# A change to a kernel

A Trainium2 kernel in raw Bass. Each change is traced through the code before it is run; then its result is given, and at the end why.

## The inputs

From the reference program:

~~~python
kernel_name = 'mk_seq_preln_d2_jaxref_r8_ba61b9'
~~~

The reference program's inputs, by name, type and shape:

~~~text
L0_attn_x: float32 [4, 1024, 128]
L0_attn_wq: float32 [128, 128]
L0_attn_bq: float32 [128]
L0_attn_wk: float32 [128, 128]
L0_attn_bk: float32 [128]
L0_attn_wv: float32 [128, 128]
L0_attn_bv: float32 [128]
L0_attn_wo: float32 [128, 128]
L0_attn_bo: float32 [128]
L0_ffn_Wqkv: float32 [6, 128, 3072]
L0_ffn_q_scale: float32 [6, 64]
L0_ffn_k_scale: float32 [6, 64]
L0_ffn_Wo: float32 [6, 1024, 128]
L0_ffn_ln_g: float32 [6, 128]
L0_ffn_ln_b: float32 [6, 128]
L0_ffn_W1: float32 [6, 128, 682]
L0_ffn_b1: float32 [6, 682]
L0_ffn_W2: float32 [6, 341, 128]
L0_ffn_b2: float32 [6, 128]
L1_attn_W_Q: float32 [128, 128]
L1_attn_W_K: float32 [128, 128]
L1_attn_W_V: float32 [128, 128]
L1_attn_W_O: float32 [128, 128]
L1_ffn_g1: float32 [128]
L1_ffn_g2: float32 [128]
L1_ffn_Wq: float32 [128, 128]
L1_ffn_Wkc: float32 [32, 128]
L1_ffn_Wvc: float32 [32, 128]
L1_ffn_Wo: float32 [128, 128]
L1_ffn_Wr: float32 [8, 128]
L1_ffn_expert_bias: float32 [8]
L1_ffn_sW1: float32 [128, 128]
L1_ffn_sW2: float32 [128, 128]
L1_ffn_sW3: float32 [128, 128]
L1_ffn_eW1: float32 [8, 128, 128]
L1_ffn_eW2: float32 [8, 128, 128]
L1_ffn_eW3: float32 [8, 128, 128]
~~~

## The kernel

This version passes the check below. Parts that the changes do not touch are left out, as marked.

~~~python
from collections import defaultdict
from contextlib import ExitStack
from itertools import cycle
import numpy as np
import concourse.bass as bass
from concourse import mybir
F32 = mybir.dt.float32
F32R = mybir.dt.float32r
BF16 = mybir.dt.bfloat16
U32 = mybir.dt.uint32
I32 = mybir.dt.int32
ACT = mybir.ActivationFunctionType
ALU = mybir.AluOpType
AX = mybir.AxisListType
P = 128
D = 128
BATCH, SEQ = 4, 1024
TILES = SEQ // P
NT = BATCH * TILES
BANK = 512
CHUNKS = SEQ // BANK
TPB = BANK // P
HEADS_PER_UNIT = 4
ROWS = P // HEADS_PER_UNIT
EPS_LN, EPS_RMS = 1e-5, 1e-6
PAUSE1, PAUSE2, CLOSED, ENDING, PREPARE = 2, 4, 3, 16, 24
MASKED = -1.0e30
DEPTH, LHEADS, LDIM, WINDOW = 6, 16, 64, 32
# ... lines 29 to 34 stand in the diff
ROUNDS, LAGS = 12, (0, 14, 23, 29)
FED_EVERY, OPENING_EVERY, PREPARING_EVERY = (3, 0), (4, 2), (6, 4)
FBLOCKS = [(k, min(P, FF - k)) for k in range(0, FF, P)]
DHEADS, DDIM = 4, 32
EXPERTS = 8
# ... lines 40 to 42 left out
        self.engine, self.passed = engine, {}
    def wait_ge(self, semaphore, value):
        if value > self.passed.get(semaphore.name, 0):
            self.passed[semaphore.name] = value
            self.engine.wait_ge(semaphore, value)
class Tally:
    def __init__(self, semaphore):
        self.semaphore, self.count = semaphore, 0
    def step(self):
        self.count += 1
        return self.semaphore, 1
    def now(self):
        return self.semaphore, self.count
# ... lines 56 to 62 left out
        self.banks = [psum[:, n, :] for n in range(8)]
        self.filled = [self.semaphore(f"bank{n}_filled") for n in range(8)]
        self.emptied = [self.semaphore(f"bank{n}_emptied") for n in range(8)]
        self.fills = [0] * 8
        self.chain = Tally(self.semaphore("vector_chain"))
# ... lines 68 to 74 left out
        self.mean_var = self.sb(scope, "mean_var", [2, TILES, 2])
        self.spread = self.sb(scope, "spread", [2, TILES, 2])
# ... lines 77 to 84 left out
    def sb(self, scope, name, shape, dt=F32):
        return scope.enter_context(self.nc.sbuf_tensor(name, [P] + list(shape), dt))
    def place(self, order, rings):
        number, slot, counts = {}, {}, {}
        for step in order:
# ... lines 90 to 105 left out
        loaded, ones_set, turned = (self.semaphore(n) for n in ("dma_constants", "ones_set", "constants_cast"))
# ... lines 107 to 123 left out
        e, q, chain, mo = self.nc.vector, self.vector, self.chain, self.moments[:, slot]
# ... lines 125 to 127 left out
    def norm_root(self, slot, rms=False):
        e, q, chain = self.nc.vector, self.vector, self.chain
# ... lines 130 to 142 left out
    def norm_apply(self, slot, src, dst, done, rms=False):
        e, q, chain = self.nc.vector, self.vector, self.chain
# ... lines 145 to 153 left out
    def inverse_root(self, dst, src, tmp, done=None):
        e, q, chain = self.nc.vector, self.vector, self.chain
# ... lines 156 to 177 left out
def bcast(ap, axis, n):
    shape = list(ap.shape)
    return ap.unsqueeze(axis).to_broadcast(shape[:axis] + [n] + shape[axis:])
def by_tile(bank):
    return bank.rearrange("p (t d) -> p t d", t=TPB)
GAP, LATE, PROBS, SIDE = 6, 3, 12, -1
# ... lines 184 to 187 left out
    at = {}
    def put(slot, *step):
        at.setdefault(slot, []).append(step)
# ... lines 191 to 226 left out
    for slot in sorted(at):
        order.extend(sorted(at[slot], key=lambda step: rank.get(step[0], 4)))
    return order
def mha_stage(chip, name, w_names, biases, rot, causal, local=None):
    nc, ins, x, ident, banks = chip.nc, chip.ins, chip.x, chip.ident, chip.banks
    filled, emptied = chip.filled, chip.emptied
    dim, scale = 8, float(1.0 / np.sqrt(np.float32(8)))
# ... lines 234 to 236 left out
    number, slot = chip.place(order, dict(
        first=cycle((0, 1, 2)), **{kind: singles for kind in ("second", "weights", "turn_x", "project", "turn_k", "turn_q1",
                                                           "turn_q2", "turn_back", "turn_o", "conclude")}))
# ... lines 240 to 245 left out
    sem = chip.semaphores(name, "dma_weights dma_bias cleared top_cleared normed rotated biased zeroed k_split q_split "
                                "v_copied rounded shifted valued finished dma_blocks blocks_cast")
    with ExitStack() as scope:
        sb = lambda label, shape, dt=F32: chip.sb(scope, f"{name}_{label}", shape, dt)
# ... lines 250 to 254 left out
        prob = [sb(f"prob{n}", [BANK]) for n in range(PROBS)]
        top2 = [sb(f"top2_{n}", [TILES, CHUNKS, HEADS_PER_UNIT]) for n in range(2)]
        top = sb("top", [TILES, HEADS_PER_UNIT])
        ot, o, rsum = sb("ot", [SEQ]), sb("o", [TILES, D]), sb("rsum", [TPB, HEADS_PER_UNIT])
        w_qkv, w_out, raw = sb("w_qkv", [3 * D]), sb("w_out", [D]), sb("raw", [4, D])
        bias = sb("bias", [4 * D]) if biases else None
# ... lines 261 to 296 left out
                at, projected = slot["project", 0, tiles.stop - 1]
# ... lines 298 to 367 left out
                        q.wait_ge(sem["shifted"], i + 1)
# ... lines 369 to 561 left out
                    q.wait_ge(sem["shifted"], i - 1)
# ... lines 563 to 579 left out
                    e.tensor_tensor(low, top[:, :, :], high.bitcast(F32), ALU.subtract).then_inc(sem["shifted"], 1)
# ... lines 581 to 610 left out
        def gpsimd_():
# ... lines 612 to 618 left out
            e.memset(qx[1][:, :, :, 3 * dim:ROWS].bitcast(F32), 0.0).then_inc(sem["cleared"], 1)
# ... lines 620 to 631 left out
            for step in order:
# ... lines 633 to 641 left out
                        q.wait_ge(sem["cleared"], 1)
# ... lines 643 to 646 left out
                if kind == "rotate":
# ... lines 648 to 663 left out
                    if i:
                        q.wait_ge(sem["cleared"], 1)
                        e.memset(qx[i % 2][:, :, :, 3 * dim:3 * dim + 2].bitcast(F32), 0.0).then_inc(sem["zeroed"], 1)
                    if biases:
                        q.wait_ge(sem["normed"], i + 1)
                        e.tensor_tensor(rows(i), rows(i), bcast(bias[:, 3 * D:4 * D], 1, TILES),
                                        ALU.add).then_inc(sem["biased"], 1)
# ... lines 671 to 674 left out
        gpsimd_()
        chip.meet()
PERIOD = 15.8
FF_BEGINS, FF_SLOTS, NORM_PARTS, LAST_PROJECT = 8, 3, 2 * TPB + 4, 3
NORM_BEGINS, NORM_STEP, APPLY_BEGINS, APPLY_STEP, BIAS_BEGINS = 2.0, 0.55, 2.0, 0.6, 6.0
MOVE_X, PLACE_X, MOVE_F, PLACE_F, SHIFT_CUT = 5.0, 12.0, 7.0, 16.5, 112
ROTS = 6
# ... lines 682 to 688 stand in the diff
EARLY = 2
INVERT_PARTS = len(PIECES["invert"])
NORM_ROOT = 2 * TPB + 1
REST = 0.7
FF_PIECES = dict(fill=(15.99, 20.10, 24.25), empty=(17.52, 21.35, 24.51))
def local_order():
    events = []
    stream = [(l, b, t) for l in range(DEPTH) for b in range(BATCH) for t in range(TILES)]
    number = {place: i for i, place in enumerate(stream)}
    def put(period, time, *step):
        events.append((PERIOD * period + time, len(events), step))
# ... lines 700 to 704 left out
    for k, (moved, placed, turned) in enumerate((((-8, 1), (-8, 1.1), (-8, 2)), ((-4, 1), (1, PLACE_X), (2, 16.0)))):
# ... lines 706 to 710 left out
            put(*turned, "rest", "turn_x", 0, k, c)
# ... lines 712 to 718 stand in the diff
        begin = 4 * TILES * l
        if l:
            put(begin - 4 * TILES + FF_BEGINS + 4, 0, "load", l)
        for c, time in enumerate(PIECES["project"]):
            put(begin - 1 if l else -8, time + 1.2, "part_qk", l, c)
            put(begin - 1 if l else -8, time + 1.9, "rest_qk", l, c)
# ... lines 725 to 730 left out
        for n, part in enumerate(parts):
# ... lines 732 to 756 left out
        for n, step in enumerate(fills):
# ... lines 758 to 768 left out
        self.chip, self.sem = chip, chip.semaphores("b", "dma_small dma_qk dma_vo dma_kept entered")
# ... lines 770 to 772 left out
        self.turned = both[:, 3 * SEQ:5 * SEQ].rearrange("p (t d) -> p t d", t=TILES)
# ... lines 774 to 776 left out
        self.w_raw, self.w_v, w_o, base, scale, self.gain, self.lift, b1 = (
            both[:, int(end) - size:int(end)] for end, size in zip(ends, sizes))
        self.w_o = w_o.rearrange("p (c d) -> p c d", c=PAIRS)
        self.base_table = base.rearrange("p (t k d) -> p t k d", t=TILES, k=4)
        self.qk_scale = scale.rearrange("p (n l d) -> p n l d", n=2, l=DEPTH)
# ... lines 782 to 792 left out
        with self.chip.nc.allow_non_contiguous_dma(reason="parameters by feature, a few thousand words"):
# ... lines 794 to 803 left out
        chip, x = self.chip, self.chip.x
        e, q, chain = chip.nc.vector, chip.vector, chip.chain
# ... lines 806 to 813 left out
def local_stage(chip, local):
    nc, ins, x, y, ident, banks = chip.nc, chip.ins, chip.x, chip.y, chip.ident, chip.banks
    filled, emptied = chip.filled, chip.emptied
    window_mask, opening_mask = (chip.masks[:, 2 * P + 2 * WINDOW * k:2 * P + 2 * WINDOW * (k + 1)] for k in range(2))
    order, stream, tile = local_order()
    single = dict(turn_x=6, turn_f=6, up=6, down=6, out=7)
    paired = dict(project=0, turn=2, turn_w=2, fold=2)
    slot, ending = {}, cycle((6, 0, 1))
    for step in order:
        kind = step[0]
        if kind in ("turn_f", "up", "down") and step[1:3] == (DEPTH - 1, BATCH - 1):
# ... lines 825 to 835 left out
        elif kind in paired or kind in single and (kind != "out" or step[2] == 0):
# ... lines 837 to 839 left out
    nth, steps_of = {}, defaultdict(list)
    for step in order:
        steps_of[step[0]].append(step)
        nth[step] = len(steps_of[step[0]])
    all_of = lambda kind, i: max(nth.get((kind, i, c), 0) for c in range(4))
    earlier = lambda step, back: steps_of[step[0]][nth[step] - 1 - back][1:] if nth[step] > back else None
    number_of = lambda l, b: BATCH * l + b
    half_of = lambda l, b, h: CHUNKS * (BATCH * l + b) + h
    early = [("turn_x", 0, b, c) for b in range(2) for c in range(CHUNKS)]
# ... lines 849 to 855 stand in the diff
        sb = lambda label, shape, dt=F32: chip.sb(scope, f"b_{label}", shape, dt)
        gain, lift, b1, qk_scale, base_table = local.gain, local.lift, local.b1, local.qk_scale, local.base_table
        b2 = sb("b2", [DEPTH, D])
        w_raw, up_raw = local.w_raw, local.w_raw[:, 0:2 * FF]
        w_qk = [sb(f"w_qk_{part}", [2 * INNER], F32R) for part in ("high", "low")]
        w1 = [sb(f"w1_{part}", [2 * FF], F32R) for part in ("high", "low")]
        w2 = [sb(f"w2_{n}", [len(FBLOCKS), D]) for n in range(2)]
        w_v, w_o = local.w_v, local.w_o
        w_vt = w_v[:, :].rearrange("p (a b) -> p a b", a=PAIRS)
        w_vo = [sb(f"w_vo{n}", [2 * PAIRS, D]) for n in range(2)]
        table = sb("table", [TILES, 4, LDIM])
        flat = x[:, :, :].rearrange("p t d -> p (t d)")
        part_of_x = [flat[:, BANK * n:BANK * (n + 1)] for n in range(8)]
        rot, prob = part_of_x[0:ROTS], [part.rearrange("p (s h k) -> p s h k", s=2, h=HPC) for part in part_of_x[ROTS:8]]
        square = [sb(f"square{n}", [BANK])[:, :] for n in range(2)]
        cross = [sb(f"cross{n}", [BANK])[:, :] for n in range(3)]
        norm = [sb(f"norm{n}", [2, 2 * LHEADS]) for n in range(2)]
        bounded = [sb(f"bounded{n}", [2 * LHEADS, 2]) for n in range(2)]
        xs_x, prev = ([sb(f"{label}{n}", [TILES, D]) for n in range(2)] for label in ("xs_x", "prev"))
        xs_f = sb("xs_f", [TILES, D])
        shifted = {what: sb(f"shifted_{what}", [TILES, D // 2]) for what in "xf"}
# ... lines 877 to 879 left out
        products = ((0, 0), (0, 1), (1, 0))
        q_t = [sb(f"q_t{n}", [PAIRS, P]) for n in range(2)]
        k_t, mixed = sb("k_t", [PAIRS, 3, P]), sb("mixed", [2 * PAIRS, P])
        prob_t = sb("prob_t", [2, 2 * PAIRS, WINDOW])
        stat = [sb(f"stat{n}", [3, HPC]) for n in range(4)]
        hidden = sb("hidden", [len(FBLOCKS), BANK])
        by_head = lambda a: a.rearrange("p (h d) -> p h d", h=HPC)
        per_head = lambda a: bcast(bcast(a, 1, 2), 3, WINDOW)
        batch = lambda b: slice(TILES * b, TILES * (b + 1))
        half_batch = lambda b, h: slice(TILES * b + TPB * h, TILES * b + TPB * (h + 1))
        xst_of = lambda l, b: xst[(BATCH * l + b) % 2]
        xs_of = lambda what, k: xs_x[k % 2] if what == "x" else xs_f
        def sync_():
# ... lines 893 to 895 left out
            for step in order:
                kind = step[0]
                if kind == "load" and step[1]:
                    l = step[1]
                    q.wait_ge(sem["parted_up"], l)
# ... lines 901 to 908 left out
                    q.wait_ge(sem["parted_qk"], 4 * (l + 1))
# ... lines 910 to 920 left out
                if kind == "move":
                    l, b, what = step[1:4]
                    if what == "f":
# ... lines 924 to 927 left out
                        tiles, heads_of = slice(lo, lo + TPB), slice(lo + 1, min(lo + TPB + 1, TILES))
                    else:
                        u, tiles, heads_of = number_of(l, b), slice(0, TILES), slice(1, TILES)
# ... lines 931 to 935 left out
                    half, to = kept_y[:, 1, batch(b), :], shifted[what]
                    q.wait_ge(sem["cleared"], 4)
                    q.wait_ge(sem[f"placed_{what}"], u)
                    for lo, hi in ((0, SHIFT_CUT), (SHIFT_CUT, P - 1)):
                        e.dma_start(to[lo + 1:hi + 1, tiles, :], half[lo:hi, tiles, :]).then_inc(sem[f"dma_{what}"], 16)
                    e.dma_start(to[0:1, heads_of, :], half[P - 1:P, heads_of.start - 1:heads_of.stop - 1, :]).then_inc(
                        sem[f"dma_{what}"], 16)
                if kind == "behind":
                    k = number_of(*step[1:])
                    before, now = prev[k % 2], xs_x[k % 2]
                    q.wait_ge(sem["placed_x"], k + 1)
                    e.dma_start(before[WINDOW:P, :, :], now[0:P - WINDOW, :, :]).then_inc(sem["dma_prev"], 16)
                    e.dma_start(before[0:WINDOW, 1:TILES, :], now[P - WINDOW:P, 0:TILES - 1, :]).then_inc(sem["dma_prev"], 16)
            for c in range(4):
# ... lines 950 to 955 stand in the diff
            started = set()
            for step in order:
                kind, i = step[0], step[1] if len(step) > 1 else None
                n, use = slot.get(step, (None, None))
                if kind == "project":
                    l, b, t = stream[i]
# ... lines 962 to 964 left out
                    q.wait_ge(sem["parted_qk"], 4 * l + c + 1)
# ... lines 966 to 969 left out
                    made.then_inc(filled[n], 1)
# ... lines 971 to 977 stand in the diff
                    made.then_inc(filled[n], 1)
                if kind == "score":
                    l, b, t = stream[i]
# ... lines 981 to 985 left out
                    for odd in range(2 if step[2] == 0 else 0):
                        n, use = slot["score", i, odd]
                        half = slice(LDIM * odd, LDIM * (odd + 1))
# ... lines 989 to 995 left out
                    for p in range(4 * step[2], 4 * step[2] + 4):
                        for w in range(WPT):
# ... lines 998 to 1005 left out
                            for lo, to in spans:
                                for odd in range(2):
                                    half = slice(LDIM * odd, LDIM * (odd + 1))
# ... lines 1009 to 1022 left out
                    q.wait_ge(sem["blocked"], all_of("block", i))
# ... lines 1024 to 1077 left out
                if kind == "up":
                    l, b, c, part, f = step[1:]
                    lo, size = FBLOCKS[f]
                    q.wait_ge(sem["parted_f"], half_of(l, b, c) + 1)
                    q.wait_ge(sem["parted_up"], l + 1)
# ... lines 1083 to 1087 left out
                if kind == "down":
# ... lines 1089 to 1094 left out
                        made = e.matmul(banks[n][:, 0:D], hidden[0:size, f, P * t:P * (t + 1)],
                                        w2[l % 2][0:size, f, :], start=f == 0, stop=f == len(FBLOCKS) - 1)
# ... lines 1097 to 1102 stand in the diff
                kind, i = step[0], step[1] if len(step) > 1 else None
                n, use = slot.get(step, (None, None))
                full = kind == "empty" or kind == "turn_x" and step in early
                if kind == "empty":
                    kind, step = step[1], step[1:]
                    i, (n, use) = step[1], slot.get(step, (None, None))
                if kind == "square":
                    r, before = nth[step] - 1, earlier(step, 2)
                    n, use = slot["project", i, step[2]]
                    q.wait_ge(filled[n], use)
# ... lines 1113 to 1122 stand in the diff
                    pairs = slice(4 * (c % 2), 4 * (c % 2) + 4)
                    by_pair = banks[n].rearrange("p (a q) -> p a q", a=4)
                    q.wait_ge(filled[n], use)
                    if i > 1:
                        for odd in range(2):
                            at, scored = slot["score", i - 2, odd]
# ... lines 1129 to 1131 left out
                if kind == "part_qk":
# ... lines 1133 to 1136 left out
                        at, projected = slot["project", tile[l - 1, BATCH - 1, TILES - 1], c]
                        q.wait_ge(filled[at], projected)
                    e.copy(w_qk[0][:, columns], w_raw[:, columns]).then_inc(sem["high_qk"], 1)
                if kind == "part_up":
# ... lines 1141 to 1144 left out
                        q.wait_ge(filled[at], ended)
# ... lines 1146 to 1155 stand in the diff
                    q.wait_ge(filled[n], use)
                    if i:
                        at, summed = slot["out", i - 1, 0]
                        q.wait_ge(filled[at], summed)
                    e.copy(mixed[:, :, WINDOW * w:WINDOW * (w + 1)],
                           banks[n].rearrange("p (h q) -> p h q", h=2 * PAIRS)).then_inc(emptied[n], 1)
                if kind == "turn_x" and full:
# ... lines 1163 to 1168 left out
                    e.copy(xst[k % 2][0][:, BANK * c:BANK * (c + 1)], banks[n]).then_inc(sem["high_x"], 1)
                if kind == "turn_f" and full:
# ... lines 1171 to 1173 left out
                    q.wait_ge(sem["parted_f"], u)
                    e.activation(xnt[:, :], banks[n], ACT.Identity, bias=lift[:, l:l + 1],
                                 scale=gain[:, l:l + 1]).then_inc(emptied[n], 1)
# ... lines 1177 to 1180 left out
                    e.copy(xnt_parts[0][:, :], xnt[:, :]).then_inc(sem["high_f"], 1)
                if kind == "up" and full and step[4]:
# ... lines 1183 to 1186 left out
                    if k:
                        before = ("down", (k - 1) // (CHUNKS * BATCH), (k - 1) // CHUNKS % BATCH, (k - 1) % CHUNKS, TPB - 1)
                        at, ended = slot[before]
# ... lines 1190 to 1201 stand in the diff
                    q.wait_ge(sem["rooted"], half_of(l, b, t // TPB) + 1)
                    e.activation(xs_f[:, t, :], xs_f[:, t, :], ACT.Identity, bias=chip.spread[:, k % 2, t, 0:1],
                                 scale=chip.spread[:, k % 2, t, 1:2]).then_inc(sem["normed"], 1)
                if kind == "gelu":
                    l, b, c = step[1:]
# ... lines 1207 to 1212 stand in the diff
                at, u, tiles = k % 2, CHUNKS * k + h, slice(TPB * h, TPB * (h + 1))
                mo, mv, sd = chip.moments[:, at], chip.mean_var[:, at], chip.spread[:, at]
                root, mean, var, tmp = sd[:, tiles, 1], mv[:, tiles, 0], mv[:, tiles, 1], sd[:, tiles, 0]
# ... lines 1216 to 1218 left out
                elif part < 2 * TPB:
                    q.wait_ge(sem["norm_parts"], last * u + part - TPB + 1)
                    made = e.bn_aggr(mv[:, TPB * h + part - TPB, :], mo[:, TPB * h + part - TPB, :])
                else:
# ... lines 1223 to 1230 stand in the diff
            for step in order:
                kind, i = step[0], step[1] if len(step) > 1 else None
                n, use = slot.get(step, (None, None))
                if kind == "enter":
                    local.enter(i)
                if kind == "empty":
# ... lines 1237 to 1241 left out
                if kind == ("rest", "turn_x"):
                    l, b, c = step[1:]
                    high, low = (part[:, BANK * c:BANK * (c + 1)] for part in xst_of(l, b))
                    q.wait_ge(sem["high_x"], nth[step])
                    e.tensor_tensor(low, banks[n], high.bitcast(F32), ALU.subtract).then_inc(emptied[n], 1)
                if kind == ("rest", "turn_f"):
                    q.wait_ge(sem["high_f"], half_of(*step[1:]) + 1)
                    e.tensor_tensor(xnt_parts[1][:, :], xnt[:, :], xnt_parts[0][:, :].bitcast(F32),
                                    ALU.subtract).then_inc(sem["parted_f"], 1)
# ... lines 1251 to 1253 left out
                    q.wait_ge(sem["high_qk"], 4 * l + c + 1)
                    e.tensor_tensor(w_qk[1][:, columns], w_raw[:, columns], w_qk[0][:, columns].bitcast(F32),
                                    ALU.subtract).then_inc(sem["parted_qk"], 1)
                if kind == "rest_up":
                    q.wait_ge(sem["high_up"], step[1] + 1)
                    e.tensor_tensor(w1[1][:, :], up_raw, w1[0][:, :].bitcast(F32), ALU.subtract).then_inc(sem["parted_up"], 1)
                if kind == "rope":
# ... lines 1261 to 1265 left out
                    q.wait_ge(sem["squared"], nth["square", i, c])
# ... lines 1267 to 1269 left out
                    q.wait_ge(sem["table"], TILES * l + t + 1)
                    e.tensor_tensor(by_head(rot[r % ROTS]), by_head(banks[n]), bcast(table[:, t, k, :], 1, HPC),
                                    ALU.mult).then_inc(*chain.step())
                    if before:
                        q.wait_ge(sem["roped"], nth["add", *before])
                    e.tensor_tensor(by_head(cross[(nth[step] - 1) % 3]), by_head(banks[n]), bcast(table[:, t, k + 1, :], 1, HPC),
                                    ALU.mult).then_inc(emptied[n], 1)
                if kind == "sum_squares":
                    c = step[2]
# ... lines 1279 to 1295 stand in the diff
                    n, use = slot["score", i, c]
                    q.wait_ge(filled[n], use)
# ... lines 1298 to 1317 stand in the diff
                    j = 2 * i + step[2]
                    q.wait_ge(sem["totalled"], nth["sum", i, step[2]])
                    e.reciprocal(stat[j % 4][:, 2, :], stat[j % 4][:, 1, :]).then_inc(sem["sums"], 1)
                if kind == "block":
                    c = step[2]
                    q.wait_ge(sem["weighed"], nth["weigh", i, c])
                    if i:
                        for w in range(WPT):
                            at, gathered = slot["gather", i - 1, w]
                            q.wait_ge(filled[at], gathered)
                    e.transpose(prob_t[:, :, HPC * c:HPC * (c + 1), :], prob[c][:, :, :, :]).then_inc(sem["blocked"], 1)
                if kind == "join":
# ... lines 1330 to 1336 left out
                    e.tensor_tensor(rows, rows, by_half(banks[n][:, 0:D]), ALU.add).then_inc(emptied[n], 1)
                if kind in ("turn_w", "fold"):
# ... lines 1339 to 1343 left out
                    else:
                        l, odd, c = step[1:]
                        if l > 1:
                            at, ended = slot["out", tile[l - 2, BATCH - 1, TILES - 1], 0]
# ... lines 1348 to 1354 stand in the diff
                        q.wait_ge(sem["normed"], TPB * (half_of(l, b, h) - 2))
                    norm_part(number_of(l, b), h, part)
                if kind == ("emptied", "up") and not step[4]:
# ... lines 1358 to 1361 left out
                    e.scalar_tensor_tensor(out=hidden[0:size, f, :], in0=banks[n][0:size, :],
                                           scalar=b1[0:size, part, f, l:l + 1], in1=hidden[0:size, f, :],
                                           op0=ALU.add, op1=ALU.mult).then_inc(emptied[n], 1)
                if kind == ("emptied", "down"):
# ... lines 1366 to 1369 left out
                    e.tensor_tensor(rows, rows, by_half(banks[n][:, 0:D]), ALU.add).then_inc(emptied[n], 1)
        def gpsimd_():
            e, q, chain = nc.gpsimd, chip.gpsimd, chip.pool_chain
            for what in "xf":
                e.memset(shifted[what][0:1, 0, :], 0.0).then_inc(sem["cleared"], 1)
            for n in range(2):
# ... lines 1376 to 1382 stand in the diff
                if kind == "table":
                    l, t = step[1:]
# ... lines 1385 to 1394 stand in the diff
                    k, done = number_of(l, b), sem[f"placed_{what}"]
                    rows, tiles, u = xs_of(what, k), slice(0, TILES), k
                    if what == "f":
                        h = step[4]
                        tiles, u = slice(TPB * h, TPB * (h + 1)), half_of(l, b, h)
# ... lines 1400 to 1402 left out
                    elif k > 1:
# ... lines 1404 to 1406 left out
                    e.tensor_copy(rows[:, tiles, 0:D // 2], kept_y[:, 0, batch(b), :][:, tiles, :]).then_inc(*chain.step())
                    q.wait_ge(*chain.now())
# ... lines 1409 to 1422 stand in the diff
                    q.wait_ge(sem["inverted"], INVERT_PARTS * (i + 1))
                    q.wait_ge(sem["roped"], nth["add", i, c])
                    e.tensor_tensor(rh, rh, bcast(norm[i % 2][:, 1, HPC * c:HPC * (c + 1)], 2, LDIM),
                                    ALU.mult).then_inc(sem["scaled"], 1)
                if kind == "weigh":
                    c = step[2]
                    j = 2 * i + c
                    pr = prob[c]
                    q.wait_ge(sem["sums"], nth["invert_sum", i, c])
                    e.tensor_tensor(pr[:, :, :, :], pr[:, :, :, :], per_head(stat[j % 4][:, 2, :]),
                                    ALU.mult).then_inc(sem["weighed"], 1)
                if kind == "bias":
                    l, b, h = step[1:]
                    rows = kept_y[:, :, half_batch(b, h), :]
# ... lines 1437 to 1439 left out
                    e.tensor_tensor(rows, rows, bcast(by_half(b2[:, l, :]), 2, TPB), ALU.add).then_inc(sem["biased"], 1)
# ... lines 1441 to 1444 left out
        def give_back(b):
            chip.gpsimd.wait_ge(chip.x_dma[b], 32)
            rows = x[:, batch(b), :].rearrange("p t (h d) -> p h t d", h=2)
            nc.gpsimd.tensor_tensor(rows, rows, kept_y[:, :, batch(b), :], ALU.add).then_inc(sem["returned"], 1)
# ... lines 1449 to 1458 left out
SCORES, BEHIND, LAG, POWERS, ADDED = DHEADS * TILES, 8, 3, 12, 8
def shared_order():
    at = {}
    def put(slot, *step):
        at.setdefault(slot, []).append(step)
# ... lines 1464 to 1501 left out
    for slot in sorted(at):
        order.extend(sorted(at[slot], key=lambda step: rank.get(step[0], 5)))
    return order
def moe_stage(chip):
    nc, ins = chip.nc, chip.ins
    with ExitStack() as scope:
        sb = lambda label, shape, dt=F32: chip.sb(scope, f"d_{label}", shape, dt)
        n_w = EXPERTS + 1
        raw, turned = [sb(f"raw{k}", [n_w, D]) for k in range(3)], [sb(f"turned{k}", [n_w, D]) for k in range(3)]
        router_raw, router, bias = sb("router_raw", [D]), sb("router", [EXPERTS]), sb("bias", [EXPERTS])
# ... lines 1512 to 1523 left out
def shared_attention(chip, experts_raw, experts, router_raw, router, experts_loaded):
    nc, ins, x, y, ident, banks = chip.nc, chip.ins, chip.x, chip.y, chip.ident, chip.banks
    filled, emptied = chip.filled, chip.emptied
    scale, width = float(1.0 / np.sqrt(np.float32(DDIM))), D + 2 * DDIM
    order = shared_order()
    side = cycle((3, 4, 5))
    number, slot = chip.place(order, dict(
        first=cycle((0, 1, 2)), **{kind: side for kind in ("second", "weights", "router", "expert", "turn_x", "project",
# ... lines 1532 to 1536 left out
    sem = chip.semaphores("d", "dma_weights cleared normed normed_rms k_split q_split v_copied shifted valued added "
                               "summed taken copied finished")
    with ExitStack() as scope:
        sb = lambda label, shape, dt=F32: chip.sb(scope, f"d_{label}", shape, dt)
# ... lines 1541 to 1847 left out
def moe_experts(chip, turned, router, bias, gains, numbers):
# ... lines 1849 to 1857 left out
    with ExitStack() as scope:
# ... lines 1859 to 2020 left out
        def gpsimd_():
            e, q = nc.gpsimd, chip.gpsimd
            for step in order:
# ... lines 2024 to 2034 left out
                elif c == CHUNKS - 1:
                    before, summed = slot["down", b, expert, 0]
# ... lines 2037 to 2044 left out
def rotary_constants():
# ... lines 2046 to 2052 left out
    cos_c, sin_c = np.cos(ang), np.sin(ang)
    sign = np.array([-1] * 4 + [1] * 4, f)
    small = np.concatenate([cos_a, sin_a * sign, cos_c, sin_c * sign], -1)
    half = np.arange(0, LDIM, 2, dtype=f)
    freqs = t[:, None] * (f(1.0) / f(10000.0) ** (half / f(LDIM)))[None, :]
    base = (half + f(0.4 * LDIM)) / f(1.4 * LDIM)
# ... lines 2059 to 2066 stand in the diff
def mask_constants():
    i = np.arange(P)
    causal_qk = np.where(i[:, None] < i[None, :], MASKED, 0.0)
    q, k = np.arange(WINDOW)[:, None], np.arange(2 * WINDOW)[None, :] - WINDOW
    window = np.where((q < k) | (q > k + WINDOW), MASKED, 0.0)
    first = np.where(k < 0, MASKED, window)
# ... lines 2073 to 2076 left out
def block_constants():
    masks = mask_constants()
    blocks = [masks[:, P * n:P * (n + 1)].reshape(4, ROWS, P).transpose(1, 0, 2) for n in range(3)]
    return np.ascontiguousarray(np.tile(np.concatenate(blocks, 1).reshape(ROWS, -1), (4, 1)))
def constants():
    small, local = rotary_constants()
    return dict(c_small=small, c_local=local, c_masks=mask_constants(), c_blocks=block_constants())
def build(nc, ins, out, stages="ABCD"):
    with ExitStack() as scope:
        chip = Chip(nc, ins, scope)
        chip.constants()
        with ExitStack() as first_stages:
            local = LocalParts(chip, first_stages)
# ... lines 2090 to 2115 left out
~~~

## The check

Each version is built for the chip and then run in the instruction-level simulator with its race detector on. The run must end, and the outputs must be finite and agree with the reference within bounds. A version can fail by a data race, a semaphore race, a deadlock, NaN or inf, wrong values, a read of memory that it has not written, or a refusal by the build. The simulator fills memory that was never written with NaN and refuses most reads of bytes that still belong to an earlier tile.

## Change 1, to the kernel above

~~~diff
--- before.py
+++ after.py
@@ -29,6 +29,7 @@
 INNER = LHEADS * LDIM
 FF = int(D * 4 * 2 / 3)
 QK_SCALE = 8.0
+SQUARES_UP, LEAST_SQUARES = 2.0 ** 16, 1e-24
 WPT = P // WINDOW
 HPC = BANK // LDIM
 PAIRS = LHEADS // 2
@@ -682,7 +683,7 @@
 PIECES = dict(
     project=(0.29, 2.26, 8.62, 12.22), square=(3.47, 8.24, 10.89, 13.29), rope=(4.23, 10.44, 11.24, 15.80),
     sum_squares=(9.15, 11.10, 12.42, 15.72), add=(12.15, 16.43, 18.41, 19.63), invert=(14.25, 15.94, 16.10),
-    scale=(18.56, 19.37, 19.62, 27.79), turn=(18.81, 20.62, 23.32, 29.42), copy_turned=(20.83, 23.54, 26.19, 30.02),
+    scale=(19.62, 27.79), turn=(18.81, 20.62, 23.32, 29.42), copy_turned=(20.83, 23.54, 26.19, 30.02),
     score=(30.62, 32.29), top=(34.55, 34.71), less=(35.28, 35.71), exp=(35.59, 36.09),
     sum=(36.29, 36.51), invert_sum=(36.39, 37.10), weigh=(36.53, 37.46), block=(37.59, 39.49),
     gather=(43.67,), spread=(42.51, 42.52, 43.74, 47.20), out=(49.64, 51.29, 52.13, 52.87), join=(54.63,))
@@ -712,7 +713,7 @@
     for i, (l, b, t) in enumerate(stream):
         for kind, times in PIECES.items():
             for c, time in enumerate(times):
-                put(i, time, kind, i, c)
+                put(i, time, kind, i, 2 + c if kind == "scale" else c)
         if b == BATCH - 1 and l + 1 < DEPTH:
             put(i, max(PIECES["add"]) + 0.5, "table", l + 1, t)
     for l in range(DEPTH):
@@ -849,7 +850,7 @@
     last_up = lambda l, b, c: ("up", l, b, c, 0, len(FBLOCKS) - 1)
     last_ff = lambda l, b: ("down", l, b, CHUNKS - 1, TPB - 1)
     sem = dict(local.sem, **chip.semaphores("b", "dma_b2 dma_up dma_ff0 dma_ff1 dma_x dma_f dma_prev placed_x placed_f "
-                               "high_qk parted_qk high_up parted_up high_x high_f parted_f table squared summed roped inverted scaled powered weighed topped totalled norm_parts "
+                               "high_qk parted_qk high_up parted_up high_x high_f parted_f table squared summed roped inverted scaled lessened weighed topped totalled norm_parts "
                                "blocked biased rooted normed gelu cleared sums returned"))
     kept, kept_y = local.kept, local.kept_y
     with ExitStack() as scope:
@@ -950,6 +951,8 @@
                 at, turned = slot["turn", len(stream) - 1, c]
                 q.wait_ge(filled[at], turned)
             for b in range(BATCH):
+                if b == BATCH - 1:
+                    q.wait_ge(sem["blocked"], all_of("block", len(stream) - 1))
                 e.dma_start(x[:, batch(b), :], kept[:, batch(b), :]).then_inc(chip.x_dma[b], 16)
         def tensor_():
             e, q = nc.tensor, chip.tensor
@@ -971,7 +974,10 @@
                 if kind == "turn":
                     c = step[2]
                     r = rot[(4 * i + c) % ROTS]
-                    q.wait_ge(sem["scaled"], nth["scale", i, c])
+                    if c < 2:
+                        q.wait_ge(sem["roped"], nth["add", i, c])
+                    else:
+                        q.wait_ge(sem["scaled"], nth["scale", i, c])
                     q.wait_ge(emptied[n], use - 1)
                     for p in range(4):
                         made = e.transpose(banks[n][:, P * p:P * (p + 1)], r[:, P * p:P * (p + 1)], ident[:, :])
@@ -1097,6 +1103,7 @@
                     made.then_inc(filled[n], 1)
         def scalar_():
             e, q = nc.scalar, chip.scalar
+            e.preload_act_table_set("natural_log_exp_and_others")
             q.wait_ge(sem["dma_small"], 176)
             q.wait_ge(sem["cleared"], 7)
             for step in order:
@@ -1113,10 +1120,16 @@
                     if before:
                         q.wait_ge(sem["summed"], nth["sum_squares", *before])
                     e.activation(square[r % 2], banks[n], ACT.Square).then_inc(sem["squared"], 1)
-                if kind == "invert" and step[2] == 0:
-                    q.wait_ge(sem["summed"], all_of("sum_squares", i))
-                    q.wait_ge(sem["inverted"], INVERT_PARTS * i)
-                    e.activation(bounded[i % 2][:, :, 0], norm[i % 2][:, 0, :], ACT.Sqrt).then_inc(sem["inverted"], 1)
+                if kind == "invert" and step[2] > 0:
+                    nm = norm[i % 2]
+                    q.wait_ge(sem["inverted"], INVERT_PARTS * i + step[2])
+                    if step[2] == 1:
+                        made = e.activation(nm[:, 1, :], nm[:, 0, :], ACT.Ln, scale=SQUARES_UP)
+                    else:
+                        if i > 1:
+                            q.wait_ge(sem["lessened"], 2 * (i - 1))
+                        made = e.activation(nm[:, 1, :], nm[:, 1, :], ACT.Exp, scale=-0.5)
+                    made.then_inc(sem["inverted"], 1)
                 if kind == "copy_turned":
                     c = step[2]
                     n, use = slot["turn", i, c]
@@ -1146,10 +1159,16 @@
                     e.copy(w1[0][:, :], up_raw).then_inc(sem["high_up"], 1)
                 if kind == "exp":
                     c = step[2]
-                    pr = prob[c]
-                    at, shifted = slot["score", i, c]
-                    q.wait_ge(emptied[at], shifted)
-                    e.activation(pr[:, :, :, :], pr[:, :, :, :], ACT.Exp).then_inc(sem["powered"], 1)
+                    j = 2 * i + c
+                    n, use = slot["score", i, c]
+                    scores = banks[n].rearrange("p (s h k) -> p s h k", s=2, h=HPC)
+                    q.wait_ge(sem["lessened"], nth["less", i, c])
+                    if i:
+                        q.wait_ge(sem["blocked"], nth["block", i - 1, c])
+                    for h in range(HPC):
+                        made = e.activation(prob[c][:, :, h, :], scores[:, :, h, :], ACT.Exp, bias=stat[j % 4][:, 0, h:h + 1],
+                                            scale=norm[i % 2][:, 1, HPC * c + h:HPC * c + h + 1])
+                    made.then_inc(emptied[n], 1)
                 if kind == "spread":
                     w = step[2]
                     n, use = slot["gather", i, w]
@@ -1190,12 +1209,16 @@
                         q.wait_ge(filled[at], ended)
                     e.activation(hidden[0:size, f, :], banks[n][0:size, :], ACT.Identity,
                                  bias=b1[0:size, part, f, l:l + 1]).then_inc(emptied[n], 1)
-                if kind == "norm" and step[4] == NORM_ROOT:
+                if kind == "norm" and step[4] in (NORM_ROOT, NORM_ROOT + 1):
                     l, b, h, part = step[1:]
                     slot_of, tiles = number_of(l, b) % 2, slice(TPB * h, TPB * (h + 1))
                     q.wait_ge(sem["norm_parts"], (NORM_PARTS - 1) * half_of(l, b, h) + part)
-                    e.activation(chip.spread[:, slot_of, tiles, 0], chip.mean_var[:, slot_of, tiles, 1],
-                                 ACT.Sqrt).then_inc(sem["norm_parts"], 1)
+                    if part == NORM_ROOT:
+                        made = e.activation(chip.spread[:, slot_of, tiles, 0], chip.mean_var[:, slot_of, tiles, 1], ACT.Ln)
+                    else:
+                        made = e.activation(chip.spread[:, slot_of, tiles, 1], chip.spread[:, slot_of, tiles, 0], ACT.Exp,
+                                            scale=-0.5)
+                    made.then_inc(sem["norm_parts"], 1)
                 if kind == "apply":
                     l, b, t = step[1:]
                     k = number_of(l, b)
@@ -1207,6 +1230,7 @@
                     at, moved = slot["up", l, b, c, 1, len(FBLOCKS) - 1]
                     q.wait_ge(emptied[at], moved)
                     e.activation(hidden[:], hidden[:], ACT.Gelu).then_inc(sem["gelu"], 1)
+                    e.preload_act_table_set("natural_log_exp_and_others")
         def vector_():
             e, q, chain = nc.vector, chip.vector, chip.chain
             def norm_part(k, h, part):
@@ -1223,8 +1247,6 @@
                     q.wait_ge(sem["norm_parts"], last * u + part)
                     if part == 2 * TPB:
                         made = e.scalar_tensor_tensor(out=var, in0=var, scalar=EPS_LN, in1=var, op0=ALU.add, op1=ALU.max)
-                    elif part == NORM_ROOT + 1:
-                        made = e.reciprocal(root, tmp)
                     else:
                         made = e.scalar_tensor_tensor(out=tmp, in0=mean, scalar=-1.0, in1=root, op0=ALU.mult, op1=ALU.mult)
                 made.then_inc(sem["rooted" if part == last else "norm_parts"], 1)
@@ -1279,17 +1301,15 @@
                     r = nth["square", i, c] - 1
                     q.wait_ge(sem["squared"], r + 1)
                     if i > 1:
+                        q.wait_ge(sem["inverted"], INVERT_PARTS * (i - 2) + 1)
+                    e.tensor_reduce(bounded[i % 2][:, HPC * c:HPC * (c + 1), 0], by_head(square[r % 2]), AX.X,
+                                    ALU.add).then_inc(sem["summed"], 1)
+                if kind == "invert" and step[2] == 0:
+                    q.wait_ge(sem["summed"], all_of("sum_squares", i))
+                    q.wait_ge(sem["inverted"], INVERT_PARTS * i)
+                    if i > 1:
                         q.wait_ge(sem["scaled"], all_of("scale", i - 2))
-                    e.tensor_reduce(norm[i % 2][:, 0, HPC * c:HPC * (c + 1)], by_head(square[r % 2]), AX.X,
-                                    ALU.add).then_inc(sem["summed"], 1)
-                if kind == "invert" and step[2] > 0:
-                    nm = norm[i % 2]
-                    q.wait_ge(sem["inverted"], INVERT_PARTS * i + step[2])
-                    if step[2] == 1:
-                        made = e.tensor_reduce(nm[:, 0, :], bounded[i % 2][:, :, :], AX.X, ALU.max)
-                    else:
-                        made = e.reciprocal(nm[:, 1, :], nm[:, 0, :])
-                    made.then_inc(sem["inverted"], 1)
+                    e.tensor_reduce(norm[i % 2][:, 0, :], bounded[i % 2][:, :, :], AX.X, ALU.max).then_inc(sem["inverted"], 1)
                 if kind == "top":
                     c = step[2]
                     j = 2 * i + c
@@ -1298,20 +1318,19 @@
                     if i > 1:
                         q.wait_ge(sem["weighed"], nth["weigh", i - 2, c])
                     e.tensor_reduce(stat[j % 4][:, 0, :], banks[n].rearrange("p (s h k) -> p h s k", s=2, h=HPC), AX.XY,
-                                    ALU.max).then_inc(sem["topped"], 1)
+                                    ALU.max, negate=True).then_inc(sem["topped"], 1)
                 if kind == "less":
+                    c = step[2]
+                    j = 2 * i + c
+                    q.wait_ge(sem["topped"], nth["top", i, c])
+                    q.wait_ge(sem["inverted"], INVERT_PARTS * (i + 1))
+                    e.tensor_tensor(stat[j % 4][:, 0, :], stat[j % 4][:, 0, :], norm[i % 2][:, 1, HPC * c:HPC * (c + 1)],
+                                    ALU.mult).then_inc(sem["lessened"], 1)
+                if kind == "sum":
                     c = step[2]
                     j = 2 * i + c
                     n, use = slot["score", i, c]
-                    q.wait_ge(sem["topped"], nth["top", i, c])
-                    if i:
-                        q.wait_ge(sem["blocked"], nth["block", i - 1, c])
-                    e.tensor_tensor(prob[c][:, :, :, :], banks[n].rearrange("p (s h k) -> p s h k", s=2, h=HPC),
-                                    per_head(stat[j % 4][:, 0, :]), ALU.subtract).then_inc(emptied[n], 1)
-                if kind == "sum":
-                    c = step[2]
-                    j = 2 * i + c
-                    q.wait_ge(sem["powered"], nth["exp", i, c])
+                    q.wait_ge(emptied[n], use)
                     e.tensor_reduce(stat[j % 4][:, 1, :], prob[c][:, :, :, :].rearrange("p s h k -> p h s k"), AX.XY,
                                     ALU.add).then_inc(sem["totalled"], 1)
                 if kind == "invert_sum":
@@ -1348,7 +1367,7 @@
                             q.wait_ge(filled[at], ended)
                         e.tensor_copy(w_vo[l % 2][:, HPC * odd + 4 * c:HPC * odd + 4 * (c + 1), :],
                                       banks[n].rearrange("p (a d) -> p a d", a=4)).then_inc(emptied[n], 1)
-                if kind == "norm" and step[4] != NORM_ROOT:
+                if kind == "norm" and step[4] not in (NORM_ROOT, NORM_ROOT + 1):
                     l, b, h, part = step[1:]
                     if part == 0:
                         q.wait_ge(sem["placed_f"], half_of(l, b, h) + 1)
@@ -1376,7 +1395,7 @@
                 e.memset(prev[n][0:WINDOW, 0, :], 0.0).then_inc(sem["cleared"], 1)
             e.memset(hidden[:], 0.0).then_inc(sem["cleared"], 1)
             for n in range(2):
-                e.memset(bounded[n][:, :, 1], 1e-12).then_inc(sem["cleared"], 1)
+                e.memset(bounded[n][:, :, 1], LEAST_SQUARES).then_inc(sem["cleared"], 1)
             q.wait_ge(sem["dma_small"], 176)
             for step in order:
                 kind, i = step[0], step[1] if len(step) > 1 else None
@@ -1385,10 +1404,15 @@
                     if l:
                         at, roped = slot["project", tile[l - 1, BATCH - 1, t], 3]
                         q.wait_ge(emptied[at], roped)
+                    first, second = slice(0, LDIM // 2), slice(LDIM // 2, LDIM)
                     for k in (0, 2):
-                        for half in (slice(0, LDIM // 2), slice(LDIM // 2, LDIM)):
-                            made = e.tensor_tensor(table[:, t, k:k + 2, half], base_table[:, t, k:k + 2, :],
-                                                   bcast(qk_scale[:, k // 2, l, half], 1, 2), ALU.mult)
+                        e.tensor_tensor(table[:, t, k:k + 2, first], base_table[:, t, k:k + 2, :],
+                                        bcast(qk_scale[:, k // 2, l, first], 1, 2), ALU.mult)
+                        e.tensor_tensor(table[:, t, k, second], base_table[:, t, k, :], qk_scale[:, k // 2, l, second],
+                                        ALU.mult)
+                        made = e.scalar_tensor_tensor(out=table[:, t, k + 1, second], in0=base_table[:, t, k + 1, :],
+                                                      scalar=-1.0, in1=qk_scale[:, k // 2, l, second], op0=ALU.mult,
+                                                      op1=ALU.mult)
                     made.then_inc(sem["table"], 1)
                 if kind == "place":
                     l, b, what = step[1:4]
@@ -1409,14 +1433,12 @@
                     e.tensor_copy(rows[:, tiles, D // 2:D], shifted[what][:, tiles, :]).then_inc(done, 1)
                 if kind == "add":
                     c = step[2]
-                    r, half = 4 * i + c, LDIM // 2
+                    r = 4 * i + c
                     at, crossed = slot["project", i, c]
-                    rh, xh = by_head(rot[r % ROTS]), by_head(cross[(nth["rope", i, c] - 1) % 3])
+                    halves = lambda a: a.rearrange("p (h s d) -> p h s d", h=HPC, s=2)
+                    turned, crossing = halves(rot[r % ROTS]), halves(cross[(nth["rope", i, c] - 1) % 3])
                     q.wait_ge(emptied[at], crossed)
-                    e.tensor_tensor(rh[:, :, 0:half], rh[:, :, 0:half], xh[:, :, half:LDIM],
-                                    ALU.subtract).then_inc(*chain.step())
-                    e.tensor_tensor(rh[:, :, half:LDIM], rh[:, :, half:LDIM], xh[:, :, 0:half],
-                                    ALU.add).then_inc(sem["roped"], 1)
+                    e.tensor_tensor(turned, turned, crossing[:, :, ::-1, :], ALU.add).then_inc(sem["roped"], 1)
                 if kind == "scale":
                     c = step[2]
                     rh = by_head(rot[(4 * i + c) % ROTS])
@@ -2059,8 +2081,9 @@
     power = (t - SEQ // 2) / f(WINDOW // 2)
     scale = base[None, :] ** power[:, None]
     cos, sin = np.cos(freqs), np.sin(freqs)
-    local = np.concatenate([cos * scale * f(QK_SCALE), sin * scale * f(QK_SCALE),
-                            cos / scale, sin / scale], -1)
+    root = f(SQUARES_UP ** 0.5)
+    local = np.concatenate([cos * scale * f(QK_SCALE) * root, sin * scale * f(QK_SCALE) * root,
+                            cos / scale * root, sin / scale * root], -1)
     by_tile = lambda a: np.ascontiguousarray(
         a.astype(f).reshape(TILES, P, -1).transpose(1, 0, 2).reshape(P, -1))
     return by_tile(small), by_tile(local)
~~~

### Trace

1. The diff, in order.
 - `SQUARES_UP`, `LEAST_SQUARES`: new constants.
 - `PIECES`: `scale` drops from four times to two. `invert`, `sum_squares` and every other time stay.
 - `put(i, time, kind, i, 2 + c if kind == "scale" else c)`: scale steps now carry c = 2, 3.
 - Semaphore `powered` becomes `lessened`.
 - `sync_`: the last batch's x load also waits on `blocked`.
 - `turn`: c < 2 waits on `roped`, otherwise on `scaled`.
 - `scalar_`: table preloads; `invert` parts 1 and 2 become Ln and Exp on `norm`; `exp` reads score banks with per-head bias and scale; norm parts 9 and 10 become Ln and Exp on `spread`.
 - `vector_`: `sum_squares` writes `bounded`; `invert` part 0 moves here; `top` is negated; `less` becomes a small product on `stat`; `sum` waits on the bank's `emptied`.
 - `gpsimd_`: floor in `bounded`, signed `table`, and a single-instruction `add`.
 - Constants: local tables are multiplied by 256.

2. Scale and floor. The tables carry root = 256, but `square` reads the projection bank before the table multiply. Ln of 65536·s, then Exp with -0.5, gives 1/(256·|q|), which cancels the 256. The old floor 1e-12 was taken on the norm; 1e-24 on the square matches it, and 65536·1e-24 is a positive normal argument for Ln. This closes.

3. Rotation. The old `add` did first half minus `xh` second half, then second half plus `xh` first half. Now `table[:, t, k + 1, second]` is negated by `scalar=-1.0`, so `cross` second half is negative, and `crossing[:, :, ::-1, :]` swaps the halves: first + (-second), second + first. The signs agree. The reversed view keeps dim 0 and steps backwards inside one partition row; the Trainium skill gives dims after 0 as element steps along the partition, so the operand is expressible. Whether the slicing helper takes a negative step is not settled by the printed lines.

4. Layer norm. NORM_PARTS = 2·4 + 4 = 12 and NORM_ROOT = 9. Parts 0 to 8 and 11 are on vector, 9 and 10 on scalar. For u = 0, part 9 waits `norm_parts` 9, part 10 waits 10, and part 11 waits 11, as last·u + part with last = 11. Each increments once, and part 11 goes to `rooted`. Part 9 writes `spread[..., 0]`, part 10 reads it and writes `spread[..., 1]`, and part 11 reads root and overwrites tmp. The chain closes on the `norm_parts` waits.

5. `bounded` and `norm` reuse. At i = 2, `sum_squares` waits `inverted` >= 3·0 + 1, the part-0 reduce of tile 0, which is the reader of `bounded[0]`. Good. Part 0 at i = 2 waits `scaled` through `all_of("scale", 0)`; that helper takes a max over c with default 0, so missing c = 0, 1 do no harm. Ln at i = 2 overwrites `norm[0][:, 1, :]` before the `lessened` wait, which stands only in part 2. Is `less` of tile 0 still reading? Ln waits `inverted` >= 7, raised by vector's part 0 of tile 2 at 14.25 + 31.6 = 45.85. Vector's `less` of tile 0 comes at 35.71, and its `sum` at 36.51 waits on the exp's `emptied`, itself behind `lessened`. The readers are ordered before.

6. Now the move of `invert` part 0 onto vector:
 `if kind == "invert" and step[2] == 0:`
 `q.wait_ge(sem["summed"], all_of("sum_squares", i))`.
 Who raises `summed`? Only the `sum_squares` branch, also on vector: `ALU.add).then_inc(sem["summed"], 1)`. Vector walks `for step in order`, and steps are put at `PERIOD * period + time`. Suspicion: does every `sum_squares` of tile i come before part 0 in that walk?
 Tile 0 times: `sum_squares=(9.15, 11.10, 12.42, 15.72)`, `invert=(14.25, 15.94, 16.10)`. Part 0 is at 14.25; `sum_squares` c = 3 is at 15.72, later.
 nth for tile 0: c = 0 is 1, c = 1 is 2, c = 2 is 3, c = 3 is 4 (tile 1 begins at 15.8 + 9.15 = 24.95). So `all_of("sum_squares", 0)` = 4.
 At 14.25 vector has issued three reduces, so `summed` can reach only 3, while the wait asks for 4. The fourth increment belongs to an instruction behind this wait in the same vector queue. The queue is in-order, so it is never reached.

7. Does anything rescue it? `Waits` drop only when a value was already passed (`if value > self.passed.get(...)`). Vector has not waited on `summed` 4 earlier; scalar's waits are kept in scalar's own record. Could the order be rearranged after `put`? The end of `local_order` is left out; the printed part keys each event by time first and then by insertion number. The passing version was indifferent to this inversion because part 0 stood on scalar: scalar stalled at 14.25 until vector, running freely, reached c = 3 at 15.72, whose `square` at 13.29 scalar had already issued. With the move, the waiter and the raiser share one queue. Tile 1 repeats the pattern: 30.05 against 31.52.

8. What follows the stall. Scalar's Ln waits `inverted` >= 1 forever, then gpsimd's `scale` waits `inverted` >= 3, tensor's `turn` for c = 2 waits `scaled`, and scores of tile 0 never come. Nothing outside vector can raise `summed`.

9. The exp rewrite, for completeness. Old: vector subtract, then exp on `prob`. Now eight activations read the PSUM bank and write SBUF; only the last increments `emptied[n]`, and the Trainium skill gives ScalarE as strict FIFO. Writing `prob[c]` waits on `blocked` of tile i - 1. The bias and scale are `[P, 1]` operands, legal on this engine.
 Head order: `turn` transposes contiguous column pairs, so pair a has heads 2a and 2a + 1 on partition halves, and `slot["score", i, odd]` is paired with `half = slice(LDIM * odd, ...)`. The fold writes `w_vo` at `HPC * odd + 4 * c`, and `block` writes `prob_t` at `HPC * c`, so bank c position h appears to hold head 2h + c. The new scale uses `norm[i % 2][:, 1, HPC * c + h]`, head 8c + h in projection order. For c = 0, h = 1 that is head 1 against head 2. The score matmul lines are left out, but the neighbours point to a wrong head's norm: finite and wrong, if ever reached.

10. The `sync_` addition: `prob` lives in parts 6 and 7 of x, which by 8 tiles per batch is the last batch's region; the new wait on the last `block` guards it. Its deletion of no other wait is apparent, so it closes.

11. Weighing. Two faults emerge. The head index in step 9 would give wrong values, but only after attention runs. The self-wait in step 6 is met at tile 0, on every schedule, since it lies in vector's own program order: `summed` >= 4 at 14.25 with the fourth raise at 15.72. The residual doubts are the unseen tail of `local_order` and a build refusal over the reversed view. Forecast: vector blocks on itself in the first tile of the local stage, and the version fails by deadlock.

Verdict before the run: it deadlocks (chance of passing: 4 in 100).

### Result

The version was refused by the build.

~~~text
ValueError: I-66689: Engine Pool is invalid for TensorScalarPtr instruction. Must be DVE. A scalar_tensor_tensor runs only on the Vector engine (DVE), and the compiler refuses the program. Use nc.vector.scalar_tensor_tensor
  line 2137, in kernel: build(nc, ins, out)
  line 2115, in build: local_stage(chip, local)
  line 1475, in local_stage: gpsimd_()
  line 1413, in gpsimd_: made = e.scalar_tensor_tensor(out=table[:, t, k + 1, second], in0=base_table[:, t, k + 1, :],
~~~

## Trying a fix

The message names the `scalar_tensor_tensor` that writes `table[:, t, k + 1, second]` in `gpsimd_`: it becomes TensorScalarPtr, which the build allows only on DVE, not Pool. The change put it there to negate half of the sine table. A repair has to supply `-base * scale` on Pool; `memset` and `tensor_tensor` already run there, so -1.0 is written in place and multiplied twice, with chain waits, needing no new tile or cross-engine order. All other printed calls of this instruction are on Vector. Two further faults follow. Step 6's self-wait holds by the printed times, so part 0 moves past 15.72. Step 9's head mismatch is likely real: transposed pair p puts head 2p + c in bank c, so `less` and `exp` must take that norm.

~~~diff
--- before.py
+++ after.py
@@ -683,5 +683,5 @@
 PIECES = dict(
     project=(0.29, 2.26, 8.62, 12.22), square=(3.47, 8.24, 10.89, 13.29), rope=(4.23, 10.44, 11.24, 15.80),
-    sum_squares=(9.15, 11.10, 12.42, 15.72), add=(12.15, 16.43, 18.41, 19.63), invert=(14.25, 15.94, 16.10),
+    sum_squares=(9.15, 11.10, 12.42, 15.72), add=(12.15, 16.43, 18.41, 19.63), invert=(15.75, 15.94, 16.10),
     scale=(19.62, 27.79), turn=(18.81, 20.62, 23.32, 29.42), copy_turned=(20.83, 23.54, 26.19, 30.02),
     score=(30.62, 32.29), top=(34.55, 34.71), less=(35.28, 35.71), exp=(35.59, 36.09),
@@ -1168,5 +1168,5 @@
                     for h in range(HPC):
                         made = e.activation(prob[c][:, :, h, :], scores[:, :, h, :], ACT.Exp, bias=stat[j % 4][:, 0, h:h + 1],
-                                            scale=norm[i % 2][:, 1, HPC * c + h:HPC * c + h + 1])
+                                            scale=norm[i % 2][:, 1, 2 * h + c:2 * h + c + 1])
                     made.then_inc(emptied[n], 1)
                 if kind == "spread":
@@ -1325,5 +1325,5 @@
                     q.wait_ge(sem["topped"], nth["top", i, c])
                     q.wait_ge(sem["inverted"], INVERT_PARTS * (i + 1))
-                    e.tensor_tensor(stat[j % 4][:, 0, :], stat[j % 4][:, 0, :], norm[i % 2][:, 1, HPC * c:HPC * (c + 1)],
+                    e.tensor_tensor(stat[j % 4][:, 0, :], stat[j % 4][:, 0, :], norm[i % 2][:, 1, c:LHEADS:2],
                                     ALU.mult).then_inc(sem["lessened"], 1)
                 if kind == "sum":
@@ -1411,7 +1411,10 @@
                         e.tensor_tensor(table[:, t, k, second], base_table[:, t, k, :], qk_scale[:, k // 2, l, second],
                                         ALU.mult)
-                        made = e.scalar_tensor_tensor(out=table[:, t, k + 1, second], in0=base_table[:, t, k + 1, :],
-                                                      scalar=-1.0, in1=qk_scale[:, k // 2, l, second], op0=ALU.mult,
-                                                      op1=ALU.mult)
+                        negated = table[:, t, k + 1, second]
+                        e.memset(negated, -1.0).then_inc(*chain.step())
+                        q.wait_ge(*chain.now())
+                        e.tensor_tensor(negated, negated, base_table[:, t, k + 1, :], ALU.mult).then_inc(*chain.step())
+                        q.wait_ge(*chain.now())
+                        made = e.tensor_tensor(negated, negated, qk_scale[:, k // 2, l, second], ALU.mult)
                     made.then_inc(sem["table"], 1)
                 if kind == "place":
~~~

The refused instruction is gone, its value is formed exactly, and the reduce now stands behind all four `sum_squares` and before Ln at 15.94. The head index rests on score lines left out; if they order heads otherwise, values go wrong. The reversed view `[:, :, ::-1, :]` in `add` is also untried, and left-out waits may count on old positions. The odds are a little better than even. Chance of passing: 56 in 100.

The patched version passed the check.

The pass confirms that the Pool `memset` and `tensor_tensor` sequence builds, that the reversed view is accepted, and that the three edits together give right values. It was not run on a chip. No run tested the moved reduce or the head index alone. The head index is a guess at left-out score lines, and the need to move the reduce rests on the left-out end of `local_order` keeping the order of the printed times. The product did not have to stay on Pool, as the try had it: the message itself names `nc.vector.scalar_tensor_tensor`, which would need its own waits between the engines. The patch cures the fault for the check; it gives up the single product, adding four chain waits per `table` step.

## Why change 1 failed

Whether an engine may issue an instruction is settled when the build emits it. That rule comes from the message, and no semaphore value or schedule enters into it. Before the change these lines were protected because the `table` step used only `tensor_tensor`.

The self-wait and the head index are likely separate faults by the printed lines, but both rest in part on left-out lines; no run showed either by itself.

On a chip. The build refuses this version, so no program exists and nothing reaches a chip.

The trace in hindsight. Step 3 went wrong. It took up the very operand, `scalar=-1.0`, and checked only the sign of the product; no step asked whether `e` in `gpsimd_()` may issue `scalar_tensor_tensor`. The assignment `e, q, chain = nc.gpsimd, chip.gpsimd, chip.pool_chain` shows the engine. The printed Pool steps of the local stage otherwise use `memset`, `tensor_copy` and `tensor_tensor`. Step 11 is false in its forecast of a deadlock: the version was never built, so the stalls of steps 6 and 8 could not occur. Its "on every schedule" also goes too far, since the end of `local_order` is left out, and its list of residual doubts leaves out the engine.

The self-wait of step 6 is right by its arithmetic (14.25 against 15.72, three raises against a wait for 4), but was never run, since the build came first. The patched version does not have it: part 0 stands at 15.75.

The head mismatch of step 9 is likely real on the printed evidence, though not run by itself, and the step missed that `less` used the same wrong slice. The patched version reads `2 * h + c` and `c:LHEADS:2`, and its values are right.

To carry over. When a change adds a `scalar_tensor_tensor`, check which engine the enclosing function issues on: by the message it runs only on the Vector engine, so on Pool the build refuses it before any semaphore matters.
